# Reordered software-pipeline prologue on all four compute engines of the macaron block (rows, rotary, Q/K operands, feed-forward round 0)

A Trainium2 kernel in raw Bass, reviewed for correctness before it was run.

## The reference

~~~python
import numpy as np
import jax
import jax.numpy as jnp
def _softmax(x, axis=-1):
    return jax.nn.softmax(x, axis=axis)
def _gelu(x):
    return jax.nn.gelu(x, approximate=True)
def _silu(x):
    return jax.nn.silu(x)
def _sigmoid(x):
    return jax.nn.sigmoid(x)
def _layernorm(x, axis=-1, eps=1e-05):
    m = jnp.mean(x, axis=axis, keepdims=True)
    v = jnp.var(x, axis=axis, keepdims=True)
    return (x - m) / jnp.sqrt(v + eps)
def _scatter_add(tgt, idx, src, axis=0):
    return tgt.at[idx].add(src)
def _segment_sum(src, seg, n):
    return jax.ops.segment_sum(src, seg, n)
kernel_name = 'mk_macaron_d1_jaxref_r8_993668'
def setup_inputs(seed: int=0):
    np.random.seed(seed)
    _w = jnp.asarray
    def _L0_attn_setup():
        import jax, jax.numpy as jnp
        import numpy as np
        BASE_FREQUENCY = 10000.0
        LRP = 17
        MIN_L = 1.0 - LRP / 100.0
        SDT_L = (BASE_FREQUENCY - MIN_L * BASE_FREQUENCY) * 2.0
        ARM_ATTENTION = 2.0
        HEADS_DIM = 64
        def _nrope(xs, base, angle_range):
            N, T, d = xs.shape
            half = d // 2
            inv_freq = base ** (-jnp.arange(half, dtype=jnp.float32) / half)
            pos = jnp.arange(T, dtype=jnp.float32)
            scale = angle_range / jnp.maximum(T - 1, 1)
            ang = pos[:, None] * inv_freq[None, :] * scale
            cos, sin = (jnp.cos(ang), jnp.sin(ang))
            x1, x2 = (xs[..., :half], xs[..., half:])
            return jnp.concatenate([x1 * cos - x2 * sin, x1 * sin + x2 * cos], axis=-1)
        key = jax.random.key(seed)
        ks = jax.random.split(key, 9)
        B, T, E = (4, 128, 128)
        x = jax.random.normal(ks[0], (B, T, E), dtype=jnp.float32)
        def w(k):
            return jax.random.normal(k, (E, E), dtype=jnp.float32) * 0.02
        z = jnp.zeros((E,), dtype=jnp.float32)
        return {'x': x, 'Wq': w(ks[1]), 'bq': z, 'Wk': w(ks[2]), 'bk': z, 'Wv': w(ks[3]), 'bv': z, 'Wo': w(ks[4]), 'bo': z, 'nrope_freq': jnp.zeros((1,), dtype=jnp.float32)}
    _L0_attn_in = _L0_attn_setup()
    def _L0_ffn_setup():
        import jax, jax.numpy as jnp
        import numpy as np
        INT8_MAX = 127.0
        def _absmax_scale(x, axes):
            amax = jnp.max(jnp.abs(x), axis=axes, keepdims=True)
            return jnp.maximum(amax, 1e-12) / INT8_MAX
        key = jax.random.key(seed)
        k1, k2 = jax.random.split(key)
        lhs = jax.random.normal(k1, (4, 1024, 128), dtype=jnp.float32)
        rhs = jax.random.normal(k2, (128, 128), dtype=jnp.float32)
        return {'lhs': lhs, 'rhs': rhs}
    _L0_ffn_in = _L0_ffn_setup()
    _d = {'L0_attn_x': _L0_attn_in['x'], 'L0_attn_Wq': _L0_attn_in['Wq'], 'L0_attn_bq': _L0_attn_in['bq'], 'L0_attn_Wk': _L0_attn_in['Wk'], 'L0_attn_bk': _L0_attn_in['bk'], 'L0_attn_Wv': _L0_attn_in['Wv'], 'L0_attn_bv': _L0_attn_in['bv'], 'L0_attn_Wo': _L0_attn_in['Wo'], 'L0_attn_bo': _L0_attn_in['bo'], 'L0_attn_nrope_freq': _L0_attn_in['nrope_freq'], 'L0_ffn_rhs': _L0_ffn_in['rhs']}
    _x0 = _d['L0_attn_x']
    _d['L0_attn_x'] = jax.random.normal(jax.random.fold_in(jax.random.key(seed), 1), (8, 512, 128), dtype=_x0.dtype)
    del _x0
    return _d
def reference(L0_attn_x, L0_attn_Wq, L0_attn_bq, L0_attn_Wk, L0_attn_bk, L0_attn_Wv, L0_attn_bv, L0_attn_Wo, L0_attn_bo, L0_attn_nrope_freq, L0_ffn_rhs):
    def _L0_attn_ref(x, Wq, bq, Wk, bk, Wv, bv, Wo, bo, nrope_freq):
        import jax, jax.numpy as jnp
        import numpy as np
        BASE_FREQUENCY = 10000.0
        LRP = 17
        MIN_L = 1.0 - LRP / 100.0
        SDT_L = (BASE_FREQUENCY - MIN_L * BASE_FREQUENCY) * 2.0
        ARM_ATTENTION = 2.0
        HEADS_DIM = 64
        def _nrope(xs, base, angle_range):
            N, T, d = xs.shape
            half = d // 2
            inv_freq = base ** (-jnp.arange(half, dtype=jnp.float32) / half)
            pos = jnp.arange(T, dtype=jnp.float32)
            scale = angle_range / jnp.maximum(T - 1, 1)
            ang = pos[:, None] * inv_freq[None, :] * scale
            cos, sin = (jnp.cos(ang), jnp.sin(ang))
            x1, x2 = (xs[..., :half], xs[..., half:])
            return jnp.concatenate([x1 * cos - x2 * sin, x1 * sin + x2 * cos], axis=-1)
        B, T, E = x.shape
        HD = HEADS_DIM
        H = E // HD
        half = HD // 2
        q = (x @ Wq + bq).reshape(B, T, H, HD).transpose(0, 2, 1, 3)
        k = (x @ Wk + bk).reshape(B, T, H, HD).transpose(0, 2, 1, 3)
        v = (x @ Wv + bv).reshape(B, T, H, HD).transpose(0, 2, 1, 3)
        q_content, q_spatial = (q[..., :half], q[..., half:])
        k_content, k_spatial = (k[..., :half], k[..., half:])
        base = jax.nn.sigmoid(nrope_freq[0]) * SDT_L + MIN_L * BASE_FREQUENCY
        rng = ARM_ATTENTION * jnp.pi
        q_spatial = _nrope(q_spatial.reshape(B * H, T, half), base, rng).reshape(B, H, T, half)
        k_spatial = _nrope(k_spatial.reshape(B * H, T, half), base, rng).reshape(B, H, T, half)
        q = jnp.concatenate([q_content, q_spatial], axis=-1)
        k = jnp.concatenate([k_content, k_spatial], axis=-1)
        score = jnp.einsum('bhqd,bhkd->bhqk', q, k) / jnp.sqrt(jnp.float32(HD))
        attn = jax.nn.softmax(score, axis=-1)
        out = jnp.einsum('bhqk,bhkd->bhqd', attn, v)
        out = out.transpose(0, 2, 1, 3).reshape(B, T, E)
        return out @ Wo + bo
    def _L0_ffn_ref(lhs, rhs):
        import jax, jax.numpy as jnp
        import numpy as np
        INT8_MAX = 127.0
        def _absmax_scale(x, axes):
            amax = jnp.max(jnp.abs(x), axis=axes, keepdims=True)
            return jnp.maximum(amax, 1e-12) / INT8_MAX
        lhs_scale = _absmax_scale(lhs, (2,))
        rhs_scale = _absmax_scale(rhs, (0,))
        q_lhs = jnp.clip(jnp.round(lhs / lhs_scale), -INT8_MAX, INT8_MAX).astype(jnp.int8)
        q_rhs = jnp.clip(jnp.round(rhs / rhs_scale), -INT8_MAX, INT8_MAX).astype(jnp.int8)
        acc = jax.lax.dot_general(q_lhs, q_rhs, (((2,), (0,)), ((), ())), preferred_element_type=jnp.int32)
        return acc.astype(jnp.float32) * lhs_scale * rhs_scale
    x = L0_attn_x
    x = x + 0.5 * _L0_ffn_ref(_layernorm(x, axis=-1), L0_ffn_rhs)
    x = x + _L0_attn_ref(_layernorm(x, axis=-1), L0_attn_Wq, L0_attn_bq, L0_attn_Wk, L0_attn_bk, L0_attn_Wv, L0_attn_bv, L0_attn_Wo, L0_attn_bo, L0_attn_nrope_freq)
    x = x + 0.5 * _L0_ffn_ref(_layernorm(x, axis=-1), L0_ffn_rhs)
    return x
_drawn_inputs = setup_inputs
def setup_inputs(seed=0):
    import zlib
    import numpy as np
    out = dict(_drawn_inputs(seed))
    spreads = {'L0_attn_bq': (0.0, 0.8),
     'L0_attn_bk': (0.0, 0.8),
     'L0_attn_bv': (0.0, 0.8),
     'L0_attn_bo': (0.0, 0.469)}
    factors = {'L0_attn_Wq': 8.0, 'L0_attn_Wk': 8.0, 'L0_attn_Wv': 8.0, 'L0_attn_Wo': 8.0}
    for name, (base, spread) in spreads.items():
        noise = np.random.default_rng([zlib.crc32(name.encode()), seed]).standard_normal(out[name].shape)
        drawn = base * np.exp(spread * noise) if base else spread * noise
        out[name] = jnp.asarray(drawn.astype(out[name].dtype))
    for name, factor in factors.items():
        out[name] = (out[name] * factor).astype(out[name].dtype)
    return out
~~~

## The kernel before

This version passed the check below.

Parts that the change does not touch are left out, as marked.

~~~python
import concourse.bass as bass
from concourse import mybir
from contextlib import ExitStack
import math
F32 = mybir.dt.float32
F32R = mybir.dt.float32r
BF16 = mybir.dt.bfloat16
ALU = mybir.AluOpType
ACT = mybir.ActivationFunctionType
AX = mybir.AxisListType
BASE_FREQUENCY = 10000.0
MIN_L = 1.0 - 17 / 100.0
SDT_L = (BASE_FREQUENCY - MIN_L * BASE_FREQUENCY) * 2.0
INT8_MAX = 127.0
LN_EPS = 1e-5
ROUND = 1.5 * 2.0 ** 23
PI_BELOW = 3.1415925
def macaron_block(nc, x_d, wq_d, bq_d, wk_d, bk_d, wv_d, bv_d, wo_d, bo_d, freq_d, rhs_d, out_d):
    NB, T, E = x_d.shape
    P = 128
    NT = T // P
    HD = 64
    H = E // HD
    HALF = HD // 4
    SCALE = 1.0 / math.sqrt(HD)
    VW = 96
# ... lines 27 to 30 left out
    with ctx:
        def sb(name, shape, dt=F32):
            return ctx.enter_context(nc.sbuf_tensor(name, shape, dt))
        def pb(name):
            return ctx.enter_context(nc.psum_tensor(name, [P, 512], F32))
        def sem(name):
            return ctx.enter_context(nc.semaphore(name))
# ... lines 38 to 70 left out
        X = sb("X", [P, NB * NT, E])
# ... lines 72 to 98 left out
        AQ = [sb(f"AQ{h}", [P, T], F32R) for h in range(H)]
        AK = [sb(f"AK{h}", [P, T], F32R) for h in range(H)]
        BQ = [sb(f"BQ{h}", [HD + 1, T], F32R) for h in range(H)]
        BK = [sb(f"BK{h}", [HD + 1, T], F32R) for h in range(H)]
        V = sb("V", [P, NB * NT, H, VW])
        PT = [sb(f"PT{h}", [P, NT, T]) for h in range(H)]
# ... lines 105 to 107 left out
        SM = [pb("SM0"), pb("SM1")]
        ST = [pb("ST0"), pb("ST1")]
        OB = [pb("OB"), ST[0]]
# ... lines 111 to 144 left out
        OFFSET = {"A": 3, "L": 2, "B": 1, "C": 0, "D": -1, "E": -2}
        FIRST, LAST = -3, NB + 1
        LOOP = (2, NB - 3)
        K_RHS_QT, K_RHS_SCALE, K_BASE, K_BV, K_ANGLES, K_C_OUT = 8, 10, 13, 14, 16, 17
        def runs(stage, s):
            if not isinstance(s, int):
                return True
            return 0 <= s + OFFSET[stage] < NB
        def steps(eng, step):
            for s in range(1, LOOP[0]):
                step(s)
            with eng.Fori(*LOOP) as s:
                step(s)
            for s in range(LOOP[1], LAST + 1):
                step(s)
        def cnt(stage, s, n=1):
            done = s + OFFSET[stage] + 1
# ... lines 162 to 185 left out
        def _(sp):
# ... lines 187 to 196 left out
            for b in range(1, NB):
                sp.wait_ge(x_loaded, 16 * b)
                sp.dma_start(seq(b).rearrange("p t e -> p (t e)"), x_v[b]).then_inc(x_loaded, 16)
            def step(s):
                if runs("B", s):
                    for h in range(H):
# ... lines 203 to 205 left out
                if runs("E", s):
                    sp.wait_ge(res_ok, cnt("E", s))
                    dst = out_v[bass.ds(s - 2, 1)].rearrange("b p n -> (b p) n")
                    sp.dma_start(dst, seq(s - 2).rearrange("p t e -> p (t e)")).then_inc(stored, 16)
            step(-1)
            step(0)
            steps(sp, step)
            sp.wait_ge(stored, 16 * NB)
        def rotate(eng, g, s, i):
            m_ok = rope_m[i]
            v = qk[:, i, :, :].rearrange("p t (h s c) -> p (t h) s c", h=H, s=2)[:, :, 1, :]
# ... lines 217 to 225 left out
            g.tensor_tensor(v, rope_c[:, i], rope_s[:, i].rearrange("p n s c -> p n (s c)"), ALU.add).then_inc(rope_ok[i], 1)
        def low_part(eng, g, s, i):
            src = qk[:, i, :, :].rearrange("p t (h d) -> p t h d", h=H)
            if i == 0:
# ... lines 230 to 235 left out
            else:
                eng.wait_ge(khi_ok, cnt("B", s))
                g.tensor_tensor(k_hl[:, :, :, 1, :], src, k_hl[:, :, :, 0, :].bitcast(F32), ALU.subtract).then_inc(klo_ok, 1)
        def add_a(eng, g, s):
            eng.wait_ge(f_y_a, cnt("A", s))
            g.tensor_tensor(seq(s + 3), f_y[:, 0:NT, :], seq(s + 3), ALU.add).then_inc(x1_ok, 1)
        def add_e(eng, g, s):
            eng.wait_ge(f_y_e, cnt("E", s))
            g.tensor_tensor(seq(s - 2), f_y[:, NT:2 * NT, :], seq(s - 2), ALU.add).then_inc(res_ok, 1)
        @block.gpsimd
        def _(pool):
            g = nc.gpsimd
            g.memset(ident[:, :], 0.0).then_inc(k_pool, 1)
            pool.wait_ge(k_pool, 1)
            g.affine_select(out=ident[:, :], in_=ident[:, :], compare_op=ALU.not_equal, fill=1.0,
                            base=0, pattern=[[-1, P]], channel_multiplier=1).then_inc(k_pool, 1)
            g.iota(pos[:, :, :], pattern=[[1, NT], [0, HALF]], base=0, channel_multiplier=NT,
                   allow_small_or_imprecise_dtypes=True).then_inc(k_pool, 1)
            g.iota(expo[:, :], pattern=[[-1, HALF]], base=0, channel_multiplier=0,
                   allow_small_or_imprecise_dtypes=True).then_inc(k_pool, 1)
            g.memset(half_pow[:, :], -0.5).then_inc(k_pool, 1)
            g.memset(q_lo[:, :, :, :].bitcast(F32), 0.0).then_inc(k_pool, 1)
            g.memset(V[:, :, :, HD:VW], 1.0).then_inc(k_pool, 1)
            for h in range(H):
                pool.wait_ge(k_pool, 7 + h)
                g.memset(BK[h][HD:HD + 1, :].bitcast(F32), 1.0).then_inc(k_pool, 1)
            def layernorm_rstd(rstd, var, n0, n1, var_ok, rstd_ok, xn_ok, count):
                pool.wait_ge(var_ok, count)
                after(pool, (True, xn_ok, count - 1))
                g.tensor_tensor(rstd[:, n0:n1], var[:, n0:n1], half_pow[:, n0:n1], ALU.pow).then_inc(rstd_ok, 1)
            def rstd_a(s):
                layernorm_rstd(f_rstd, f_var, 0, NT, fa_var_ok, fa_rstd_ok, f_xn_a, cnt("A", s))
            def rstd_l(s):
                layernorm_rstd(a_rstd, a_var, 0, NT, a_var_ok, a_rstd_ok, a_xn_ok, cnt("L", s))
            def rstd_e(s):
                layernorm_rstd(f_rstd, f_var, NT, 2 * NT, fe_var_ok, fe_rstd_ok, f_xn_e, cnt("D", s))
            def add_c_out(s):
                pool.wait_ge(a_xn_ok, cnt("B", s))
                if isinstance(s, int) and s == -1:
                    pool.wait_ge(k_dve, K_C_OUT)
                g.tensor_tensor(seq(s + 1), seq(s + 1), c_out[:, :].unsqueeze(1).broadcast_to([P, NT, E]),
                                ALU.add).then_inc(x1c_ok, 1)
            def step(s):
                if runs("B", s):
                    add_c_out(s)
                if runs("A", s):
                    rstd_a(s)
                if runs("B", s):
                    rotate(pool, g, s, 0)
                    rotate(pool, g, s, 1)
                    low_part(pool, g, s, 0)
                    low_part(pool, g, s, 1)
                if runs("L", s):
                    rstd_l(s)
                if runs("D", s):
                    rstd_e(s)
                if runs("E", s) and not (isinstance(s, int) and s == LAST):
                    add_e(pool, g, s)
                if runs("A", s):
                    add_a(pool, g, s)
            pool.wait_ge(k_pool, 9)
            rstd_a(-3)
            rstd_a(-2)
            pool.wait_ge(k_dve, K_BASE)
            g.tensor_tensor(inv_freq[:, :], base[:, 3:4].broadcast_to([P, HALF]), expo[:, :], ALU.pow).then_inc(k_pool, 1)
            rstd_l(-2)
            rstd_a(-1)
            pool.wait_ge(k_act, 2)
            g.tensor_tensor(trig[:, 0], sines[:, 0], sines[:, 0], ALU.mult)
            g.tensor_tensor(trig[:, 1], sines[:, 0], sines[:, 1], ALU.mult).then_inc(k_pool, 1)
            pool.wait_ge(k_pool, 11)
            for h in range(H):
                for j in range(2):
                    g.tensor_scalar(cos2[:, :, h, j, :], trig[:, 0], -2.0, 1.0, ALU.mult, ALU.add)
                    last = g.tensor_scalar(sin2[:, :, h, j, :], trig[:, 1], (-2.0, 2.0)[j], None, ALU.mult)
            last.then_inc(k_pool, 1)
            rotate(pool, g, -1, 0)
            low_part(pool, g, -1, 0)
            rstd_l(-1)
            add_c_out(-1)
            add_c_out(0)
            rotate(pool, g, 0, 0)
            rotate(pool, g, 0, 1)
            rstd_a(0)
            low_part(pool, g, 0, 0)
            low_part(pool, g, 0, 1)
            rstd_l(0)
            add_a(pool, g, 0)
            steps(pool, step)
        @block.scalar
        def _(act):
            a = nc.scalar
            act.wait_ge(ld_w, 16)
            a.activation(base[:, 0:1], freq[:, :], ACT.Exp, scale=-1.0).then_inc(k_act, 1)
            def exponentials(s, h, kts):
                for kt in kts:
                    act.wait_ge(st_ps[h], prev("C", s, NT) + kt + 1)
                    if kt == 0:
                        after(act, (True, pv_ps[h], prev("C", s)))
                    a.activation(PT[h][:, kt, :], ST[kt % 2][:, :], ACT.Exp, scale=SCALE).then_inc(exp_ok[h], 1)
            def q_low(s, h):
                act.wait_ge(bq_ps[h], cnt("C", s))
                after(act, (True, st_ps[h], prev("C", s, NT)))
                a.activation(BQ[h][:, :], (M2, M0)[h][0:HD + 1, :], ACT.Copy).then_inc(bq_ok[h], 1)
            def q_operand(s, h):
                act.wait_ge(aq_ps[h], cnt("B", s))
                a.activation(AQ[h][:, :], SM[0][:, :], ACT.Copy).then_inc(aq_ok[h], 1)
            def k_operand(s, h):
                act.wait_ge(ak_ps[h], cnt("B", s))
                after(act, (True, bk_ok[h], prev("B", s, 16)))
                a.activation(AK[h][:, :], SM[1][:, :], ACT.Copy).then_inc(ak_ok[h], 1)
            def normal_rows(b, xn, sh, rstd, o, shifted, xn_ok, used, tiles=range(NT)):
                if tiles[0] == 0:
                    act.wait_ge(*shifted)
                    after(act, (True, *used))
                for t in tiles:
                    last = a.activation(xn[:, o + t:o + t + 1, :], tile_of(b, t), ACT.Identity, bias=sh[:, o + t:o + t + 1],
                                        scale=rstd[:, o + t:o + t + 1])
                if tiles[-1] == NT - 1:
                    last.then_inc(xn_ok, 1)
            def rows_a(s):
                normal_rows(s + 3, f_xn, f_shift, f_rstd, 0, (fa_shift_ok, cnt("A", s) - 1), f_xn_a, (f_xs_ok, rounds(s) - 1))
            def rows_l(s):
                normal_rows(s + 2, a_xn, a_shift, a_rstd, 0, (a_shift_ok, cnt("L", s) - 1), a_xn_ok, (a_xnTp, prev("L", s)))
            def rows_e(s, tiles):
                normal_rows(s - 2, f_xn, f_shift, f_rstd, NT, (fe_shift_ok, cnt("E", s)), f_xn_e, (f_xs_ok, rounds(s) - 1), tiles)
            def copy_xnT(s):
                act.wait_ge(a_xnTp, cnt("B", s))
                after(act, (True, v_ps, prev("B", s)))
                a.activation(xnT[:, :], M1[:, :], ACT.Copy).then_inc(xnT_ok, 1)
            def q_high(s):
                act.wait_ge(rope_ok[0], cnt("B", s))
                after(act, (True, aq_ps[1], prev("B", s)))
                a.activation(q_hi[:, :, :, :, :].rearrange("p t h s d -> p (t h) s d"),
                             qk[:, 0, :, :].rearrange("p t (h d) -> p (t h) d", h=H).unsqueeze(2).broadcast_to([P, NT * H, 2, HD]),
                             ACT.Copy).then_inc(qhi_ok, 1)
            def k_high(s):
                act.wait_ge(rope_ok[1], cnt("B", s))
                after(act, (True, ak_ps[1], prev("B", s)))
                a.activation(k_hl[:, :, :, 0, :], qk[:, 1, :, :].rearrange("p t (h d) -> p t h d", h=H), ACT.Copy).then_inc(khi_ok, 1)
            def copy_f_qt(s):
                lo, hi = slots(s)
                act.wait_ge(f_qtp, rounds(s))
                a.activation(f_qt[:, lo:hi, :], ffn_bank(s)[:, :].bitcast(BF16)[:, lo * P:hi * P].rearrange("p (t n) -> p t n", n=P),
                             ACT.Copy).then_inc(f_qt_ok, 1)
            def copy_v(s):
                act.wait_ge(v_ps, cnt("B", s))
                a.activation(V[:, bass.ds((s + 1) * NT, NT), :, 0:HD], M0[:, :].rearrange("p (t h d) -> p t h d", t=NT, h=H),
                             ACT.Copy).then_inc(v_ok, 1)
            def step(s):
                if runs("B", s):
                    copy_xnT(s)
                if isinstance(s, int) and s == LAST - 1:
                    rows_e(s, range(NT))
                if runs("D", s):
                    act.wait_ge(oT_ps, cnt("D", s))
                    after(act, (True, y_ps, prev("D", s)))
                    a.activation(oT[:, :], M2[:, :], ACT.Copy).then_inc(oT_ok, 1)
                if runs("E", s) and runs("C", s):
                    rows_e(s, (0, 1))
                if runs("C", s):
                    q_low(s, 0)
                if runs("E", s) and runs("C", s):
                    rows_e(s, (2, 3))
                if runs("C", s):
                    exponentials(s, 0, range(NT))
                if runs("A", s):
                    rows_a(s)
                if runs("B", s):
                    q_high(s)
                if runs("C", s):
                    q_low(s, 1)
                if runs("B", s):
                    k_high(s)
                if runs("C", s):
                    exponentials(s, 1, (0, 1))
                if runs("B", s):
                    q_operand(s, 0)
                if runs("C", s):
                    exponentials(s, 1, (2, 3))
                copy_f_qt(s)
                if runs("B", s):
                    k_operand(s, 0)
                    q_operand(s, 1)
                    k_operand(s, 1)
                if runs("L", s):
                    rows_l(s)
                if runs("B", s):
                    copy_v(s)
            copy_f_qt(-3)
            rows_a(-2)
            act.wait_ge(k_dve, K_ANGLES)
            a.activation(sines[:, :, :, :], half_angle[:, :, :, :], ACT.Sin).then_inc(k_act, 1)
            a.activation(exp_early[:, :], freq[:, :], ACT.Exp)
            copy_xnT(-1)
            copy_f_qt(-2)
            rows_a(-1)
            k_high(-1)
            q_high(-1)
            k_operand(-1, 0)
            q_operand(-1, 0)
            k_operand(-1, 1)
            q_operand(-1, 1)
            copy_v(-1)
            rows_l(-1)
            q_low(0, 0)
            copy_xnT(0)
            exponentials(0, 0, (0, 1))
            copy_f_qt(-1)
            exponentials(0, 0, (2, 3))
            q_high(0)
            q_low(0, 1)
            k_high(0)
            exponentials(0, 1, (0, 1))
            q_operand(0, 0)
            rows_a(0)
            exponentials(0, 1, (2, 3))
            k_operand(0, 0)
            q_operand(0, 1)
            k_operand(0, 1)
            copy_f_qt(0)
            rows_l(0)
            copy_v(0)
            steps(act, step)
        @block.vector
        def _(dve):
            v = nc.vector
            n = [0]
            def const(ins):
                n[0] += 1
                ins.then_inc(k_dve, 1)
                dve.wait_ge(k_dve, n[0])
            def base_frequency():
                dve.wait_ge(k_act, 1)
                dve.wait_ge(k_pool, 4)
                const(v.tensor_scalar(base[:, 1:2], base[:, 0:1], 1.0, None, ALU.add))
                v.tensor_scalar(expo[:, :], expo[:, :], 1.0 / HALF, None, ALU.mult)
                const(v.reciprocal(base[:, 2:3], base[:, 1:2]))
                const(v.tensor_scalar(base[:, 3:4], base[:, 2:3], SDT_L, MIN_L * BASE_FREQUENCY, ALU.mult, ALU.add))
            def rotary_angles():
                dve.wait_ge(k_pool, 10)
                const(v.tensor_tensor(angle[:, :, :], pos[:, :, :], inv_freq[:, :].unsqueeze(1).broadcast_to([P, NT, HALF]), ALU.mult))
                v.tensor_scalar(half_angle[:, 0], angle[:, :, :], math.pi / (T - 1), PI_BELOW, ALU.mult, ALU.min)
                const(v.tensor_scalar(half_angle[:, 1], angle[:, :, :], -math.pi / (T - 1), math.pi / 2, ALU.mult, ALU.add))
            def ffn_weight():
                dve.wait_ge(k_pe, 1)
                const(v.tensor_copy(rhs_t[:, :], M0[:, 0:E]))
                const(v.tensor_reduce(rstat[:, 0:1], rhs_t[:, :], AX.X, ALU.max, apply_absolute_value=True))
                const(v.tensor_scalar(rstat[:, 1:2], rstat[:, 0:1], 1e-12, 1.0 / INT8_MAX, ALU.max, ALU.mult))
                const(v.reciprocal(rstat[:, 2:3], rstat[:, 1:2]))
                v.tensor_scalar(rhs_diag[:, :], ident[:, :], rstat[:, 1:2], None, ALU.mult)
                const(v.tensor_scalar(rhs_q0[:, :], rhs_t[:, :], rstat[:, 2:3], None, ALU.mult))
                const(v.tensor_scalar(rhs_qt[:, :], rhs_q0[:, :], ROUND, -ROUND, ALU.add, ALU.add))
            def ffn_weight_back():
                dve.wait_ge(k_pe, 2)
                const(v.tensor_copy(rhs_q[:, :], M1[:, 0:E // 2].bitcast(BF16)))
                dve.wait_ge(k_pe, 3)
                const(v.tensor_copy(rhs_scale[:, :], M2[:, 0:E]))
            def output_constant():
                dve.wait_ge(ld_w3, 16 * 8)
                v.tensor_copy(ident_r[:, :], ident[:, :])
                const(v.tensor_scalar(bv_mat[:, :], ones[:, :], bv_col[:, 0:1], None, ALU.mult))
            def output_constant_done():
                dve.wait_ge(k_pe, 4)
                const(v.tensor_tensor(c_out[:, :], M0[:, 0:E], bo_row[:, :], ALU.add))
            def row_max(s, h, qts):
                for qt in qts:
                    dve.wait_ge(sm_ps[h], prev("C", s, NT) + qt + 1)
                    v.tensor_reduce(q_lo[:, h, qt, HD:HD + 1], SM[qt % 2][:, :], AX.X, ALU.max, negate=True).then_inc(max_ok[h], 1)
            def normalise(s, h, stage):
                ob = OB[h][:, 0:NT * VW].rearrange("p (t c) -> p t c", c=VW)
                dve.wait_ge(pv_ps[h], cnt(stage, s))
                v.reciprocal(rsum[:, h, :], ob[:, :, HD]).then_inc(rsum_ok[h], 1)
                dve.wait_ge(rsum_ok[h], cnt(stage, s))
                after(dve, (True, oT_ps, prev(stage, s)))
                v.tensor_tensor(o_tok[:, :, h, :], ob[:, :, 0:HD], rsum[:, h, :].unsqueeze(2).broadcast_to([P, NT, HD]),
                                ALU.mult).then_inc(o_ok[h], 1)
            A_STATS = (fa_stats_ok, fa_mv_ok, fa_var_ok)
            L_STATS = (a_stats_ok, a_mv_ok, a_var_ok)
            E_STATS = (fe_stats_ok, fe_mv_ok, fe_var_ok)
# ... lines 516 to 531 left out
            def rows(xn, b, mv, rstd, o, rstd_ok, xn_ok, count):
# ... lines 533 to 537 left out
                last.then_inc(xn_ok, 1)
            def stats_a(s):
                apart(dve)
                dve.wait_ge(x_loaded, cnt("A", s, 16))
# ... lines 542 to 548 left out
            def stats_e(s):
# ... lines 550 to 552 left out
                statistics(s - 1, f_stats, f_mv, f_var, NT, E_STATS, cnt("D", s))
            def shift_a(s):
                shift(f_shift, f_mv, f_rstd, 0, fa_rstd_ok, fa_shift_ok, f_xn_a, cnt("A", s))
            def shift_l(s):
# ... lines 557 to 586 left out
            def dequantise(s, o, mm, bank, ok):
# ... lines 588 to 592 left out
                last.then_inc(ok, 1)
            def dequantise_a(s):
                dequantise(s, 0, (f_mm_a, cnt("A", s)), M2, f_y_a)
            def dequantise_e(s):
                dequantise(s, NT, (f_mm_e, cnt("E", s)), M1, f_y_e)
            def step(s):
                if runs("C", s):
                    row_max(s, 0, (0,))
                if runs("D", s):
                    normalise(s, 1, "D")
                if runs("C", s):
                    row_max(s, 0, (1, 2, 3))
                if runs("A", s):
                    stats_a(s)
                if runs("B", s):
                    add_bias(s, 0)
                    add_bias(s, 1)
                if runs("C", s):
                    row_max(s, 1, (0, 1))
                if runs("A", s):
                    shift_a(s)
                if runs("C", s):
                    row_max(s, 1, (2, 3))
                if isinstance(s, int) and s == LAST:
                    rows(f_xn, s - 2, f_mv, f_rstd, NT, fe_rstd_ok, f_xn_e, cnt("E", s))
                quantise(s)
                if runs("C", s):
                    normalise(s, 0, "C")
                if runs("D", s):
                    dve.wait_ge(y_ps, cnt("D", s))
                    dve.wait_ge(x1c_ok, cnt("D", s))
                    v.tensor_tensor(seq(s - 1), M2[:, :].rearrange("p (t e) -> p t e", t=NT), seq(s - 1), ALU.add).then_inc(x2_ok, 1)
                if runs("L", s):
                    stats_l(s)
                if runs("D", s):
                    stats_e(s)
                if runs("L", s):
                    shift_l(s)
                if runs("A", s):
                    dequantise_a(s)
                if runs("D", s) and not (isinstance(s, int) and s == LAST - 1):
                    shift_e(s)
                if runs("E", s):
                    dequantise_e(s)
                if isinstance(s, int) and s == LAST:
                    add_e(dve, v, s)
            dve.wait_ge(k_pool, 2)
            const(v.tensor_copy(ident_b[:, :], ident[:, :]))
            const(v.memset(ones[:, :], 1.0))
            stats_a(-3)
            ffn_weight()
            rows(f_xn, -3 + 3, f_mv, f_rstd, 0, fa_rstd_ok, f_xn_a, cnt("A", -3))
            quantise(-3)
            ffn_weight_back()
            base_frequency()
            stats_a(-2)
            output_constant()
            dequantise_a(-3)
            shift_a(-2)
            add_a(dve, v, -3)
            stats_l(-2)
            rotary_angles()
            output_constant_done()
            stats_a(-1)
            rows(a_xn, -2 + 2, a_mv, a_rstd, 0, a_rstd_ok, a_xn_ok, cnt("L", -2))
            quantise(-2)
            shift_a(-1)
            add_bias(-1, 0)
            add_bias(-1, 1)
            rotate(dve, v, -1, 1)
            low_part(dve, v, -1, 1)
            dequantise_a(-2)
            add_a(dve, v, -2)
            stats_l(-1)
            row_max(0, 0, (0, 1))
            shift_l(-1)
            row_max(0, 0, (2, 3))
            quantise(-1)
            add_bias(0, 0)
            row_max(0, 1, (0, 1))
            add_bias(0, 1)
            row_max(0, 1, (2, 3))
            stats_a(0)
            dequantise_a(-1)
            shift_a(0)
            add_a(dve, v, -1)
            quantise(0)
            normalise(0, 0, "C")
            stats_l(0)
            shift_l(0)
            dequantise_a(0)
            steps(dve, step)
        @block.tensor
        def _(pe):
            t_ = nc.tensor
            pe.wait_ge(k_pool, 2)
            pe.wait_ge(ld_w2, 16)
            t_.transpose(M0[:, 0:E], rhs_sb[:, :], ident[:, :]).then_inc(k_pe, 1)
            pe.wait_ge(k_dve, K_RHS_QT)
            t_.transpose(M1[:, 0:E // 2].bitcast(BF16), rhs_qt[:, :], ident_b[:, :]).then_inc(k_pe, 1)
            t_.matmul(M2[:, 0:E], ones[:, :], rhs_diag[:, :], start=True, stop=True).then_inc(k_pe, 1)
            def output_constant():
                pe.wait_ge(k_dve, K_BV)
                pe.wait_ge(ld_w3, 16 * 8)
                t_.matmul(M0[:, 0:E], bv_mat[:, :], w_o[:, :], start=True, stop=True).then_inc(k_pe, 1)
            def score_for_max(s, h, qt):
                if qt == 0:
                    pe.wait_ge(aq_ok[h], cnt("C", s))
                    pe.wait_ge(ak_ok[h], cnt("C", s))
                if qt < 2 and h == 0:
                    pe.wait_ge((aq_ok if isinstance(s, int) and s == 0 else ak_ok)[1], cnt("C", s))
                if qt >= 2:
                    pe.wait_ge(max_ok[h], prev("C", s, NT) + qt - 1)
                elif h:
                    pe.wait_ge(max_ok[0], prev("C", s, NT) + qt + 3)
                t_.matmul(SM[qt % 2][:, :], AQ[h][:, qt * P:(qt + 1) * P], AK[h][:, :], start=True, stop=True).then_inc(sm_ps[h], 1)
            def q_low(s, h):
                pe.wait_ge(max_ok[h], cnt("C", s, NT))
                if isinstance(s, int) and s == 0:
                    pe.wait_ge(qlo_ok, cnt("C", s))
                if h == 0:
                    after(pe, (runs("D", s), oT_ok, cnt("D", s)), (isinstance(s, int) and s == 0, f_y_a, 2),
                          (runs("A", s - 1), f_y_a, prev("A", s)))
                else:
                    after(pe, (runs("B", s), q_ok, cnt("B", s)), (True, v_ok, cnt("C", s)))
                for qt in range(NT):
                    last = t_.transpose((M2, M0)[h][0:HD + 1, qt * P:(qt + 1) * P].bitcast(F32R), q_lo[:, h, qt, :], ident_r[:, :])
                last.then_inc(bq_ps[h], 1)
            def scores(s, h, kts):
                if kts[0] == 0:
                    pe.wait_ge(bq_ok[h], cnt("C", s))
                    pe.wait_ge(bk_ok[h], cnt("C", s, 16))
                    if isinstance(s, int) and s == 0:
                        pe.wait_ge(k_pool, 9)
                for kt in kts:
                    if kt >= 2:
                        pe.wait_ge(exp_ok[h], prev("C", s, NT) + kt - 1)
                    elif h:
                        pe.wait_ge(exp_ok[0], prev("C", s, NT) + kt + 3)
                    elif kt == 0:
                        after(pe, (True, exp_ok[1], prev("C", s, NT)))
                        after(pe, (True, o_ok[1], prev("C", s)))
                    t_.matmul(ST[kt % 2][:, :], AK[h][:, kt * P:(kt + 1) * P], AQ[h][:, :], start=True, stop=False)
                    t_.matmul(ST[kt % 2][:, :], BK[h][:, kt * P:(kt + 1) * P], BQ[h][:, :], start=False, stop=True).then_inc(st_ps[h], 1)
            def values(s, h, qt):
                b = s
                if qt == 0:
                    pe.wait_ge(exp_ok[h], cnt("C", s, NT))
                    if h == 0:
                        pe.wait_ge(v_ok, cnt("C", s))
                        after(pe, (True, o_ok[0], prev("C", s)))
                for kt in range(NT):
                    last = t_.matmul(OB[h][:, qt * VW:(qt + 1) * VW], PT[h][:, kt, qt * P:(qt + 1) * P], V[:, bass.ds(b * NT + kt, 1), h, :].rearrange("p t c -> p (t c)"),
                                     start=(kt == 0), stop=(kt == NT - 1))
                if qt == NT - 1:
                    last.then_inc(pv_ps[h], 1)
            def project(i, bank, ok, tiles=range(NT)):
                for t in tiles:
                    last = t_.matmul(bank[:, t * E:(t + 1) * E], xnT[:, t * P:(t + 1) * P], w_qkv[:, i, :], start=True, stop=True)
                if tiles[-1] == NT - 1:
                    last.then_inc(ok, 1)
            def q_operand(s, h):
                pe.wait_ge(qhi_ok, cnt("B", s))
                if h == 0:
# ... lines 757 to 762 left out
                last.then_inc(aq_ps[h], 1)
            def k_operand(s, h):
                pe.wait_ge(klo_ok, cnt("B", s))
                if h:
# ... lines 767 to 770 left out
                last.then_inc(ak_ps[h], 1)
            def keep_clock(n):
                for _ in range(n):
                    t_.matmul(ST[0][:, 0:E], ident[:, :], ident[:, :], start=True, stop=True)
# ... lines 775 to 791 left out
            def project_o(s, tiles):
# ... lines 793 to 797 left out
                if tiles[-1] == NT - 1:
                    last.then_inc(y_ps, 1)
            def ffn_transpose(s):
                lo, hi = slots(s)
                pe.wait_ge(f_q_ok, rounds(s))
# ... lines 803 to 805 left out
                last.then_inc(f_qtp, 1)
            def ffn_product_a(s):
                pe.wait_ge(f_qt_ok, rounds(s))
                after(pe, (runs("D", s), x2_ok, cnt("D", s)), (runs("C", s), bq_ok[0], cnt("C", s)),
# ... lines 810 to 818 left out
            def step(s):
                A, B, C, D, E_ = (runs(stage, s) for stage in "ABCDE")
# ... lines 821 to 840 left out
                    project_q(s)
                if C:
                    q_low(s, 0)
                if B:
                    project(1, M1, k_ps)
                if C:
                    score_for_max(s, 1, 0)
                    scores(s, 0, (0, 1))
                    score_for_max(s, 1, 1)
                if D:
                    project_o(s, (0, 1))
                if C:
                    scores(s, 0, (2, 3))
                    score_for_max(s, 1, 2)
                if D:
                    project_o(s, (2, 3))
                if C:
                    score_for_max(s, 1, 3)
                    values(s, 0, 0)
                    values(s, 0, 1)
                    q_low(s, 1)
                    values(s, 0, 2)
                    scores(s, 1, (0, 1))
                    values(s, 0, 3)
                if B:
                    q_operand(s, 0)
                    project_v(s, (0, 1))
                if C:
                    scores(s, 1, (2, 3))
                ffn_transpose(s)
                if B:
                    project_v(s, (2, 3))
                    k_operand(s, 0)
                if C:
                    values(s, 1, 0)
                if A:
                    ffn_product_a(s)
                if E_:
                    ffn_product_e(s)
                if B:
                    q_operand(s, 1)
                    k_operand(s, 1)
                if C:
                    values(s, 1, 1)
                    values(s, 1, 2)
            ffn_transpose(-3)
            pe.wait_ge(k_dve, K_RHS_SCALE)
            ffn_product_a(-3)
            output_constant()
            pe.wait_ge(a_stats_ok, 1)
            keep_clock(8)
            transpose_xn(-1)
            project_q(-1)
            ffn_transpose(-2)
            project(1, M1, k_ps)
            ffn_product_a(-2)
            project_v(-1, range(NT))
            keep_clock(8)
            k_operand(-1, 0)
            q_operand(-1, 0)
            k_operand(-1, 1)
            q_operand(-1, 1)
            keep_clock(3)
            for qt in range(NT):
                score_for_max(0, 0, qt)
            q_low(0, 0)
            score_for_max(0, 1, 0)
            score_for_max(0, 1, 1)
            transpose_xn(0)
            scores(0, 0, (0, 1))
            project_q(0)
            ffn_transpose(-1)
            scores(0, 0, (2, 3))
            project(1, M1, k_ps)
            score_for_max(0, 1, 2)
            ffn_product_a(-1)
            values(0, 0, 0)
            score_for_max(0, 1, 3)
            values(0, 0, 1)
            q_low(0, 1)
            values(0, 0, 2)
            scores(0, 1, (0, 1))
            values(0, 0, 3)
            q_operand(0, 0)
            project_v(0, (0, 1))
            scores(0, 1, (2, 3))
            project_v(0, (2, 3))
            k_operand(0, 0)
            values(0, 1, 0)
            q_operand(0, 1)
            k_operand(0, 1)
            ffn_transpose(0)
            values(0, 1, 1)
            ffn_product_a(0)
            values(0, 1, 2)
            steps(pe, step)
_INS = ["L0_attn_x", "L0_attn_Wq", "L0_attn_bq", "L0_attn_Wk", "L0_attn_bk", "L0_attn_Wv", "L0_attn_bv",
        "L0_attn_Wo", "L0_attn_bo", "L0_attn_nrope_freq", "L0_ffn_rhs"]
def kernel(**inputs):
    import numpy as _np
    import concourse.bacc as _bacc
    from concourse import mybir as _mybir
    from concourse.bass_utils import run_bass_kernel_spmd as _run
    nc = _bacc.Bacc("TRN2", target_bir_lowering=False, num_devices=1)
    arrays, args = {}, []
    for name in _INS:
        a = _np.ascontiguousarray(inputs[name])
        arrays[f"in_{name}"] = a
        args.append(nc.dram_tensor(f"in_{name}", a.shape, _mybir.dt.from_np(a.dtype), kind="ExternalInput").ap())
    shape = inputs["L0_attn_x"].shape
    out = nc.dram_tensor("out", shape, _mybir.dt.float32, kind="ExternalOutput").ap()
    macaron_block(nc, *args, out)
    return _run(nc, [arrays], core_ids=[0]).results[0]["out"]
~~~

## The change

The change rearranges the unrolled start-up so that each engine follows nearly the order of the steady-state `step`. The Pool engine's hand-written round 0 becomes `step(0)`. Scalar and Tensor build the first Q and K operands in the order q0, k0, q1, k1, and row normalisation moves off the path to the first scores. Vector interleaves its statistics with the bias adds. A few extra `keep_clock` matmuls fill the waits between the first score tiles so that the PE clock stays up.

~~~diff
--- before.py
+++ after.py
@@ -298,9 +298,8 @@
             rstd_a(-2)
             pool.wait_ge(k_dve, K_BASE)
             g.tensor_tensor(inv_freq[:, :], base[:, 3:4].broadcast_to([P, HALF]), expo[:, :], ALU.pow).then_inc(k_pool, 1)
             rstd_l(-2)
-            rstd_a(-1)
             pool.wait_ge(k_act, 2)
             g.tensor_tensor(trig[:, 0], sines[:, 0], sines[:, 0], ALU.mult)
             g.tensor_tensor(trig[:, 1], sines[:, 0], sines[:, 1], ALU.mult).then_inc(k_pool, 1)
             pool.wait_ge(k_pool, 11)
@@ -309,19 +308,13 @@
                     g.tensor_scalar(cos2[:, :, h, j, :], trig[:, 0], -2.0, 1.0, ALU.mult, ALU.add)
                     last = g.tensor_scalar(sin2[:, :, h, j, :], trig[:, 1], (-2.0, 2.0)[j], None, ALU.mult)
             last.then_inc(k_pool, 1)
             rotate(pool, g, -1, 0)
+            rstd_a(-1)
             low_part(pool, g, -1, 0)
             rstd_l(-1)
             add_c_out(-1)
-            add_c_out(0)
-            rotate(pool, g, 0, 0)
-            rotate(pool, g, 0, 1)
-            rstd_a(0)
-            low_part(pool, g, 0, 0)
-            low_part(pool, g, 0, 1)
-            rstd_l(0)
-            add_a(pool, g, 0)
+            step(0)
             steps(pool, step)
         @block.scalar
         def _(act):
             a = nc.scalar
@@ -428,33 +421,33 @@
             a.activation(sines[:, :, :, :], half_angle[:, :, :, :], ACT.Sin).then_inc(k_act, 1)
             a.activation(exp_early[:, :], freq[:, :], ACT.Exp)
             copy_xnT(-1)
             copy_f_qt(-2)
+            q_high(-1)
+            k_high(-1)
+            q_operand(-1, 0)
+            k_operand(-1, 0)
+            q_operand(-1, 1)
+            k_operand(-1, 1)
+            copy_v(-1)
             rows_a(-1)
-            k_high(-1)
-            q_high(-1)
-            k_operand(-1, 0)
-            q_operand(-1, 0)
-            k_operand(-1, 1)
-            q_operand(-1, 1)
-            copy_v(-1)
             rows_l(-1)
             q_low(0, 0)
             copy_xnT(0)
             exponentials(0, 0, (0, 1))
             copy_f_qt(-1)
             exponentials(0, 0, (2, 3))
+            rows_a(0)
             q_high(0)
             q_low(0, 1)
             k_high(0)
             exponentials(0, 1, (0, 1))
             q_operand(0, 0)
-            rows_a(0)
             exponentials(0, 1, (2, 3))
+            copy_f_qt(0)
             k_operand(0, 0)
             q_operand(0, 1)
             k_operand(0, 1)
-            copy_f_qt(0)
             rows_l(0)
             copy_v(0)
             steps(act, step)
         @block.vector
@@ -652,30 +645,30 @@
             add_a(dve, v, -3)
             stats_l(-2)
             rotary_angles()
             output_constant_done()
-            stats_a(-1)
             rows(a_xn, -2 + 2, a_mv, a_rstd, 0, a_rstd_ok, a_xn_ok, cnt("L", -2))
             quantise(-2)
-            shift_a(-1)
             add_bias(-1, 0)
+            stats_a(-1)
             add_bias(-1, 1)
             rotate(dve, v, -1, 1)
+            dequantise_a(-2)
             low_part(dve, v, -1, 1)
-            dequantise_a(-2)
             add_a(dve, v, -2)
+            shift_a(-1)
             stats_l(-1)
             row_max(0, 0, (0, 1))
             shift_l(-1)
             row_max(0, 0, (2, 3))
             quantise(-1)
+            stats_a(0)
             add_bias(0, 0)
             row_max(0, 1, (0, 1))
+            shift_a(0)
             add_bias(0, 1)
             row_max(0, 1, (2, 3))
-            stats_a(0)
             dequantise_a(-1)
-            shift_a(0)
             add_a(dve, v, -1)
             quantise(0)
             normalise(0, 0, "C")
             stats_l(0)
@@ -895,15 +888,16 @@
             project(1, M1, k_ps)
             ffn_product_a(-2)
             project_v(-1, range(NT))
             keep_clock(8)
+            q_operand(-1, 0)
             k_operand(-1, 0)
-            q_operand(-1, 0)
+            q_operand(-1, 1)
             k_operand(-1, 1)
-            q_operand(-1, 1)
             keep_clock(3)
             for qt in range(NT):
                 score_for_max(0, 0, qt)
+                keep_clock((0, 3, 0, 3)[qt])
             q_low(0, 0)
             score_for_max(0, 1, 0)
             score_for_max(0, 1, 1)
             transpose_xn(0)
@@ -923,16 +917,16 @@
             values(0, 0, 3)
             q_operand(0, 0)
             project_v(0, (0, 1))
             scores(0, 1, (2, 3))
+            ffn_transpose(0)
             project_v(0, (2, 3))
             k_operand(0, 0)
             values(0, 1, 0)
+            ffn_product_a(0)
             q_operand(0, 1)
             k_operand(0, 1)
-            ffn_transpose(0)
             values(0, 1, 1)
-            ffn_product_a(0)
             values(0, 1, 2)
             steps(pe, step)
 _INS = ["L0_attn_x", "L0_attn_Wq", "L0_attn_bq", "L0_attn_Wk", "L0_attn_bk", "L0_attn_Wv", "L0_attn_bv",
         "L0_attn_Wo", "L0_attn_bo", "L0_attn_nrope_freq", "L0_ffn_rhs"]
~~~

## The check

The check is the build for the chip, then a run in the instruction-level simulator with its race detector on. The run must end, and the outputs must be finite and agree with the reference within bounds. The ways it can end:

A. it passes
B. a data race: two accesses to the same memory (SBUF, PSUM or DRAM) that nothing orders, a PSUM bank conflict among them
C. a semaphore race: a wait that different increments can meet, or an increment or clear that is not ordered with a wait and can change what the wait sees
D. deadlock or hang: instructions wait on each other for ever, whether the build finds the cycle, the simulator stops, or the run times out
E. NaN or inf turns up in an output or on the way
F. wrong values: finite, but they differ from the reference by more than the check allows
G. a read of memory that was never written or still holds another tile's data, or an access out of bounds
H. the build refuses the kernel: no space, an operand or instruction that the hardware rules do not allow, or a check of the builder such as low-precision accumulation
I. the chip stops the program with an error

## The review, before the run

The change moves only prologue calls. The waits inside the helpers stay as they were, so the question is which helper relied on the old order.

**Least trusted: PSUM bank `SM[1]` between `k_operand(-1, 1)` and `score_for_max(0, 0, 1)`.**
- Scalar evacuates Q operands from `SM[0]` and K operands from `SM[1]`: `a.activation(AK[h][:, :], SM[1][:, :], ACT.Copy).then_inc(ak_ok[h], 1)`.
- The max scores then reuse both banks through `SM[qt % 2]`.
- The guard is `if qt < 2 and h == 0: pe.wait_ge((aq_ok if isinstance(s, int) and s == 0 else ak_ok)[1], cnt("C", s))`. It waits for the last of the four evacuations.
- In the old prologue Scalar ran k0, q0, k1, q1. There `aq_ok[1] >= 1` meant that both banks were drained, hence the special case for s = 0.
- The new Scalar order is q0, k0, q1, k1. The last is now `ak_ok[1]`, yet the guard still names `aq_ok[1]` at s = 0.

PE waits from `k_operand(-1, 1)` up to `score_for_max(0, 0, 1)`:
- qt = 0 waits for `aq_ok[0] >= 1`, `ak_ok[0] >= 1` and `aq_ok[1] >= 1`.
- qt = 1 waits for `aq_ok[1] >= 1` again. The `max_ok` branches need qt >= 2 or h = 1.
- `keep_clock` adds matmuls and no wait. `keep_clock((0, 3, 0, 3)[qt])` adds none after qt = 0.

All of these can hold while Scalar's copy `SM[1]` -> `AK[1]` is pending or running. The first wait on `ak_ok[1]` is in `score_for_max(0, 1, 0)`, too late. A PE write and a Scalar read of one bank are therefore unordered. The skill's PSUM page calls such an overlap a bank collision. The three warm-up matmuls and score 0 may delay the write enough for values to survive, but they do not order it.

`SM[0]` is safe: `aq_ok[1]` does cover its last reader.

**Deadlock, traced through s = 0.**
- Pool `rstd_a(-1)` needs `stats_a(-1)` (`fa_var_ok` 3), which Vector runs after `add_bias(-1, 0)`, and `f_xn_a >= 2` from `rows_a(-2)`. Both are reachable.
- `low_part(dve, v, -1, 1)` follows `dequantise_a(-2)`. That needs PE `ffn_product_a(-2)`, which comes before the operand transposes.
- Scalar `rows_a(-1)` needs `fa_shift_ok >= 2`. Vector's `shift_a(-1)` precedes the row maxima, so there is no cycle.
- Scalar `rows_a(0)` needs `fa_shift_ok >= 3`. `shift_a(0)` needs Pool `rstd_a(0)`, which needs `a_xn_ok >= 2` from the earlier `rows_l(-1)` and `f_xn_a >= 3`. This closes without later Scalar work.
- PE `ffn_transpose(0)` needs `quantise(0)`, which needs `rows_a(0)`. `copy_f_qt(0)` follows `exponentials(0, 1, (2, 3))`, whose scores PE issues first.

**Other buffers.**
- `f_rstd`, `f_shift` and `f_xn` keep their `f_xn_a` and `f_xs_ok` guards at the moved places.
- `step(0)` on Pool expands to the same calls; only `rstd_a(0)` moves ahead of the rotations. D and E do not run at s = 0.
- `add_c_out(0)` still waits for `a_xn_ok >= 2` before it rewrites `seq(1)`.
- The extra `keep_clock` calls write `ST[0]` before `scores(0, 0, ...)`, when no other engine has read it. PE order covers the overwrite.
- `ffn_product_a(0)` ahead of `q_operand(0, 1)` matches the order in `step`.
- Increment totals per semaphore are unchanged. No shape, dtype or arithmetic changes.

Chances: A 7%, B 86%, C 1%, D 3%, E 0.5%, F 1.5%, G 0.5%, H 0.3%, I 0.2%.

Forecast: B

## The result

The version failed with a data race.

~~~text
PsumBankConflict: PSUM bank conflict (core 0): PE WRITE(SM1) and the earlier Activation READ(SM1) both use PSUM bank 1, partitions 0-31, and nothing orders them: the earlier instruction is Activation instruction #16 and engine PE is only synchronized with Activation instructions through #15. Two engines may not access one 2048-byte PSUM bank within the same 32-partition quadrant at the same time, reads included and whether or not their bytes overlap (here partitions 0-127 on Activation and 0-127 on PE): the bank is one single-ported RAM per partition and the hardware does not arbitrate. On trn2 the NEFF runs to completion and NRT reports TRAINIUM_NC_ERROR_TYPE_PSUM_COLLISION (NRT_EXEC_COMPLETED_WITH_ERR, code 1004), a colliding read can return corrupted data and a colliding Activation or DVE write is mostly dropped; measured for every pairing of a PE write, an Activation read or write and a DVE read or write in one block, clean across quadrants and across banks. Order the two with a semaphore wait, or put them on different banks. (neuron-cc's scheduler fences such pairs, in a pass concourse does not run; Tile serializes the accesses to each PSUM bank.)
Prior Instruction I-434 : ACT Activation wait:S[ak_ps1]>=1 out=[dt.float32r@AK1_set:[[512, 128], [1, 512]]] in=[dt.float32@SM1_set:[[512, 128], [1, 512]], 0, 1, 0] func=ActivationFunctionType.Copy  update:S[ak_ok1]++1
Current Instruction I-1967 :  PE Matmult wait:S[aq_ok1]>=1 out=[dt.float32@SM1_set:[[512, 128], [1, 512]]] in=[dt.float32r@AK0_set:[[512, 128], [1, 512]], dt.float32r@AQ0_set+128:[[512, 128], [1, 128]]] start_tensor_calc=True stop_tensor_calc=True tile_size=(128, 128) tile_position=(0, 0)  update:S[sm_ps0]++1
~~~

## The repair

A later version passed the same check. Against the failing version:

~~~diff
--- before.py
+++ after.py
@@ -687,19 +687,19 @@
             def output_constant():
                 pe.wait_ge(k_dve, K_BV)
                 pe.wait_ge(ld_w3, 16 * 8)
                 t_.matmul(M0[:, 0:E], bv_mat[:, :], w_o[:, :], start=True, stop=True).then_inc(k_pe, 1)
             def score_for_max(s, h, qt):
                 if qt == 0:
                     pe.wait_ge(aq_ok[h], cnt("C", s))
                     pe.wait_ge(ak_ok[h], cnt("C", s))
                 if qt < 2 and h == 0:
-                    pe.wait_ge((aq_ok if isinstance(s, int) and s == 0 else ak_ok)[1], cnt("C", s))
+                    pe.wait_ge(ak_ok[1], cnt("C", s))
                 if qt >= 2:
                     pe.wait_ge(max_ok[h], prev("C", s, NT) + qt - 1)
                 elif h:
                     pe.wait_ge(max_ok[0], prev("C", s, NT) + qt + 3)
                 t_.matmul(SM[qt % 2][:, :], AQ[h][:, qt * P:(qt + 1) * P], AK[h][:, :], start=True, stop=True).then_inc(sm_ps[h], 1)
             def q_low(s, h):
                 pe.wait_ge(max_ok[h], cnt("C", s, NT))
                 if isinstance(s, int) and s == 0:
                     pe.wait_ge(qlo_ok, cnt("C", s))
~~~

## Why

**The fault.** The guard on the score banks names one semaphore, and the change moved the event it stood for.

Scalar drains the Q operands from `SM[0]` and the K operands from `SM[1]`. The K copy is `a.activation(AK[h][:, :], SM[1][:, :], ACT.Copy).then_inc(ak_ok[h], 1)`. PE then reuses both banks for the first scores through `SM[qt % 2]`. The wait that should protect the first `SM[1]` reuse against the last K copy is:

`pe.wait_ge((aq_ok if isinstance(s, int) and s == 0 else ak_ok)[1], cnt("C", s))`

At s = 0 this is `aq_ok[1] >= 1`, because `cnt("C", 0)` starts from 0 + 0 + 1.

In the passing version Scalar ran k0, q0, k1, q1. The last drain was `q_operand(-1, 1)`, so its increment of `aq_ok[1]` implied that the `SM[1]` copy before it was done. The new order is q0, k0, q1, k1, and `k_operand(-1, 1)` now follows the increment that PE waits for.

**How the message comes about.** Count the activations of the new Scalar prologue:
- base `Exp` is 1, and `copy_f_qt(-3)` is 2.
- `rows_a(-2)` is 3 to 6.
- `Sin` is 7, and `exp_early` is 8.
- `copy_xnT(-1)` is 9, and `copy_f_qt(-2)` is 10.
- `q_high(-1)` is 11, and `k_high(-1)` is 12.
- the operands q0, k0, q1, k1 are 13, 14, 15 and 16.

This agrees with the tool: PE is synchronised with Activation "only … through #15", which is q1, and the reader of `SM1` is #16, which is k1. The tool's prior instruction writes `AK1` and updates `ak_ok1`.

The current PE instruction reads `AQ0_set+128`, which is `qt * P` for qt = 1. It writes `SM1` after `wait:S[aq_ok1]>=1`. That is `score_for_max(0, 0, 1)`. PE's first wait on `ak_ok[1]` would come in `score_for_max(0, 1, 0)`, after this write.

**The repair.** One line changes: the wait becomes `pe.wait_ge(ak_ok[1], cnt("C", s))` for every s.
- At s = 0 it asks for `ak_ok[1] >= 1`, which is the increment of the conflicting copy itself, so the write to `SM[1]` is ordered after that read.
- `SM[0]` stays covered, because `q_operand(-1, 1)` precedes `k_operand(-1, 1)` on the in-order Scalar queue.
- It adds no cycle: PE issues `k_operand(-1, 1)` before the scores, and Scalar needs no score to finish it.
- For s other than 0 the expression was already `ak_ok[1]`, which matches the steady `step`, where Scalar's operand copies also end with `k_operand(s, 1)`.

This is a cure: it adds the missing order and hides nothing from the detector. The repaired version passed the same check.

The rest of the change stands in the repaired version and passed: Pool's `step(0)`, the moved rows and statistics on Scalar and Vector, the moved `ffn_transpose(0)` and `ffn_product_a(0)`, and the extra `keep_clock` calls. None of these needed altering.

**Not settled.** The message reports missing order. It does not show that the two accesses overlapped in simulated time, or that any value came out wrong. Going back to the old Scalar and PE operand order with the old wait, while keeping the other moves, would also restore the implied order (not run).

## On a chip

It can do harm on a chip if the matmul into `SM[1]` and the Scalar read overlap in time. By the Trainium skill's PSUM page, "PSUM — Partial Sum Buffer", such a pair on one bank and quadrant is not arbitrated: the run ends with status 1004, and the colliding read can return wrong data, which here would go into `AK[1]`. Whether this schedule really overlaps on hardware was not run.

## The review in hindsight

The review was right. The deciding step was to read the special case `aq_ok if isinstance(s, int) and s == 0 else ak_ok` as a statement about Scalar's old order, and then to compare it with the new order: "The last is now `ak_ok[1]`, yet the guard still names `aq_ok[1]` at s = 0." It also found the later wait in `score_for_max(0, 1, 0)` and showed that it comes too late.

The remark on timing, "The three warm-up matmuls and score 0 may delay the write", is fair: PE issues `keep_clock(3)` after the `k_operand(-1, 1)` that releases Scalar's copy and before the write to `SM[1]`. If `aq_ok[1]` arrives only after those three matmuls, score 0 alone stands between that increment and the write. Neither orders the two accesses, as the review says, and the forecast does not depend on the delay.

## What to carry to other kernels

When a change reorders operations on one engine, list every wait on another engine that takes one increment as proof that earlier operations are done. Check that the named operation is still the last one. A special case for the first trip, such as a different semaphore at s = 0, often records an order peculiar to the prologue, so it has to be checked again when the prologue is made like the loop. For PSUM, check the order bank by bank against the earlier accesses of every other engine, reads included, since two engines may not access one bank and quadrant at the same time.
